# A change to a kernel

A Trainium2 kernel in raw Bass. Each change is traced through the code before it is run; then its result is given, and at the end why.

## The inputs

The reference program's inputs, by name, type and shape:

~~~text
L0_attn_x: float32 [8, 512, 256]
L0_attn_ln_w: float32 [2, 256]
L0_attn_ln_b: float32 [2, 256]
L0_attn_in_proj_w: float32 [2, 1160, 256]
L0_attn_conv_w: float32 [2, 640, 4]
L0_attn_conv_b: float32 [2, 640]
L0_attn_dt_bias: float32 [2, 8]
L0_attn_A_log: float32 [2, 8]
L0_attn_D: float32 [2, 8]
L0_attn_rms_w: float32 [2, 512]
L0_attn_out_proj_w: float32 [2, 256, 512]
L0_ffn_gate_w: float32 [256, 8]
L0_ffn_gate_b: float32 [8]
L0_ffn_w1: float32 [8, 256, 2048]
L0_ffn_b1: float32 [8, 2048]
L0_ffn_w2: float32 [8, 1024, 256]
L0_ffn_b2: float32 [8, 256]
~~~

## The kernel

This version passes the check below. Parts that the changes do not touch are left out, as marked.

~~~python
from contextlib import ExitStack
import concourse.bass as bass
from concourse import mybir
F32 = mybir.dt.float32
F16 = mybir.dt.float16
I32 = mybir.dt.int32
U32 = mybir.dt.uint32
ALU = mybir.AluOpType
ACT = mybir.ActivationFunctionType
AX = mybir.AxisListType
P = 128
NB, T, D = 8, 512, 256
NK = T // P
KD = D // P
# ... lines 15 to 24 left out
NTOK = NB * T
NTILE = NTOK // P
W1N, W2N = KD * 2 * FF, NF * D
# ... lines 28 to 33 left out
QW = D + 3
W_OTHER, W_MORE, E_MIN = D, D + 1, D + 2
WB = 3
NJ = (2 * NTOK) // P + NE - 1
NJ += -NJ % WB
NJT = NJ + WB
LG = NK
CLEAR_STEPS = 10
CLEAR = (NJ - NTILE) // CLEAR_STEPS
assert CLEAR * CLEAR_STEPS == NJ - NTILE
# ... lines 44 to 58 left out
        self.eng, self.sem, self.base, self.per, self.n = eng, sem, per * unit, per, 0
# ... lines 60 to 110 left out
def build(nc, x, w_in, conv_w, conv_b, ln_w, ln_b, dt_bias, a_log, d_skip, rms_w, w_out,
          gate_w, gate_b, w_exp, b1, b2, out):
    h1 = nc.dram_tensor("h1", [NB, T, D], F32, kind="Internal").ap()
    hx = nc.dram_tensor("hx", [NB, T, D], F32, kind="Internal").ap()
    x1_rows = nc.dram_tensor("x1_rows", [NTOK, D], F32, kind="Internal").ap()
    queue = nc.dram_tensor("queue", [DUMMY + 4 * P, QW], F32, kind="Internal").ap()
    step_rows = nc.dram_tensor("step_rows", [2, NK * NH, P], F32, kind="Internal").ap()
    answer = nc.dram_tensor("answer", [NJ * P, D], F32, kind="Internal").ap()
    ctx = ExitStack()
    with ctx:
        def sb(name, shape, dt=F32):
            return ctx.enter_context(nc.sbuf_tensor(name, shape, dt))
        def sem(name):
            return ctx.enter_context(nc.semaphore(name))
# ... lines 125 to 133 left out
        route = sb("route", [P, NTILE, 2])
# ... lines 135 to 143 left out
        arena = sb("arena", [P, ARENA])
        def carver():
            at = [0]
            def carve(*shape, dt=F32, peek=False):
                n = 1
                for s in shape:
                    n *= s
                if dt is F16:
                    n //= 2
                ap = arena[:, at[0]:at[0] + n]
                assert at[0] + n <= ARENA, at[0] + n
                if not peek:
                    at[0] += n
                if dt is not F32:
                    ap = ap.bitcast(dt)
                if len(shape) == 2:
                    ap = ap.rearrange("p (a b) -> p a b", a=shape[0])
                elif len(shape) == 3:
                    ap = ap.rearrange("p (a b c) -> p a b c", a=shape[0], b=shape[1])
                elif len(shape) == 4:
                    ap = ap.rearrange("p (a b c d) -> p a b c d", a=shape[0], b=shape[1], c=shape[2])
                return ap
            return carve
        carve = carver()
        win = carve(2, 2, KD, DPROJ, dt=F16)
        hln = carve(2, NK, D)
        uT = carve(2, 2, KD, T, dt=F16)
        uf = carve(KD, T)
        acc = carve(2, T)
        xcT = carve(2, NCT, T)
        wout = carve(2, 2, NCT, D, dt=F16)
        cw, cb = carve(2, NC, TAPS), carve(2, NC)
        lnw, lnb = carve(MAMBA_UNITS + 1, KD), carve(MAMBA_UNITS + 1, KD)
        rmsw = carve(2, NCT)
        dtb, aneg, dsk = carve(2, NH), carve(2, NH), carve(2, NH)
        gw, gb = carve(KD, NE), carve(NE)
        hres = carve(2, NK, D)
        bT, cT = carve(2, T), carve(2, T)
        zs = carve(2, NK, DI)
        step_t, step_b = carve(2, P), carve(NK, NH * P)
        xs, dtx, xw, xd = carve(2, NH, HD), carve(2, NH, HD), carve(2, NH, HD), carve(2, NH, HD)
        decay, mix = carve(NH, P), carve(2, NH, P)
        bs = carve(2, NK, DS)
        ex = carve(2, 3, NK * NH)
        wdt = carve(2, NK, NH)
        wout_raw = [carve(NCT, D, peek=True)]
        y1, y2 = carve(2, NH, HD), carve(2, NH, HD)
        state, state_d = carve(2, NH, HD), carve(NH, HD)
        gT = carve(2, 2, NCT, P, dt=F16)
        junk = carve(DI)
        wout_raw.append(carve(NCT, D, peek=True))
        x1T = carve(KD, T)
        st6, mv, ve, rs, nm, nb = carve(NK, 6), carve(NK, 2), carve(NK), carve(NK), carve(NK), carve(NK)
        rst6, rmv, rve, rrs, rnm, rnb = carve(NK, 6), carve(NK, 2), carve(NK), carve(NK), carve(NK), carve(NK)
        ss, sve, srs = carve(2, NK), carve(NK), carve(NK)
        dtr, nab, e1, l1 = carve(NK, NH), carve(NK, NH), carve(NK, NH), carve(NK, NH)
        dt_s, a_s = carve(2, NK, NH), carve(2, NK, NH)
        logit, top8 = carve(NK, NE), carve(NK, 8)
        top_i, top_f = carve(NK, 8, dt=U32), carve(NK, 8)
        gap, p2 = carve(NK), carve(NK)
        oh1, oh2, oh = carve(NK, NE), carve(NK, NE), carve(NK, NE)
        pos, pick, base = carve(NK, NE), carve(2, NK, NE), carve(NK, NE)
        pw = carve(NK, 2)
        slot = carve(2, 2 * NK, dt=U32)
        win_raw = carve(2, KD, DPROJ, peek=True)
        g = carve(2, NH, HD)
        ob = carve(2, NK, D)
        x1b = carve(2, NK, QW)
        sgn, e_gt = carve(NK), carve(NK)
        carve = carver()
        w_raw = carve(WEX)
        w_split = carve(2, 2, WEX, dt=F16)
        b1a, b1v = carve(NE, 2 * NF), carve(NE, NF)
        b2a = carve(NE, D)
        xq = carve(WB, QW)
        e_tab, w_eq, w_row, b_row = carve(NJT), carve(WB), carve(WB), carve(WB, D)
        xh, xl = carve(WB, KD, P, dt=F16), carve(WB, KD, P, dt=F16)
        sg = carve(2, 4, P)
        acth, actl = carve(WB, NF, P, dt=F16), carve(WB, NF, P, dt=F16)
        yt = carve(WB, D)
        cnt, moved = carve(NE), carve(NE - 1)
        behind, shift = carve(NTILE, NE - 1), carve(NTILE)
        rows_u = carve(NTILE, 2)
        nt, end = carve(NE), carve(NE)
        tcmp = carve(NE, NTILE)
        j128 = carve(NTILE)
        cmp_, cmp_nt = carve(NJT, NE), carve(NJT, NE)
        ej, stj, usedj, tmpj = carve(NJT), carve(NJT), carve(NJT), carve(NJT)
        plan_f = carve(3 * NJT + 2 * NE + WB)
        plan_i = carve(3 * NJT + 2 * NE + WB, dt=I32)
        fst, fmv = carve(NB, LG, 6), carve(NB, LG, 2)
        fve, fsd, frs, fnb = carve(NB, LG), carve(NB, LG), carve(NB, LG), carve(NB, LG)
        total = carve(NTILE, D)
        rows_lh = carve(2, NTILE)
        slot_lh = carve(2, NTILE, dt=U32)
# ... lines 239 to 244 stand in the diff
        pm = ctx.enter_context(nc.psum_tensor("pm", [P, T], F32))
        py = ctx.enter_context(nc.psum_tensor("py", [P, T], F32))
        pz = ctx.enter_context(nc.psum_tensor("pz", [P, T], F32))
        CBT, IDENT4 = pe_[0][:, 0:P], pe_[1]
        CS, STEP, BTR = pm[:, 0:3 * NK * NH], pm[0:NK * NH, P:2 * P], pm[:, 0:NK * DS]
        OUT = pm[:, T - D:T]
        consts = sem("consts")
        params = sem("params")
        prepared = sem("prepared")
        hln_in = [sem("hln_in0"), sem("hln_in1")]
        hres_in = [sem("hres_in0"), sem("hres_in1")]
        ln_var = sem("ln_var")
        ln_rs = sem("ln_rs")
        ln_done = sem("ln_done")
        a_full = [sem("a_full0"), sem("a_full1")]
        a_free = [sem("a_free0"), sem("a_free1")]
        sp_in = sem("sp_in")
        sp_ln = sem("sp_ln")
        a_ready = sem("a_ready")
        acc_init = sem("acc_init")
        xc_done = sem("xc_done")
        pt_full, pt_free = sem("pt_full"), sem("pt_free")
        cs_full, ex_ready = sem("cs_full"), sem("ex_ready")
        btr_full, bs_ready = sem("btr_full"), sem("bs_ready")
        out_full, out_free = sem("out_full"), sem("out_free")
        cb_full = sem("cb_full")
        step_out = sem("step_out")
        step_in = [sem(f"step_in{k}") for k in range(NK)]
        scan_done = sem("scan_done")
        wdt_ready = sem("wdt_ready")
        m_done = sem("m_done")
        dtx_ready = sem("dtx_ready")
        xw_ready = sem("xw_ready")
        xd_ready = sem("xd_ready")
        y_full, y_free = sem("y_full"), sem("y_free")
        z_full, z_free = sem("z_full"), sem("z_free")
        s_ready = sem("s_ready")
        sd_ready = sem("sd_ready")
        ysum_ready = sem("ysum_ready")
        g_ready = sem("g_ready")
        ss_ready = sem("ss_ready")
        sve_ready, srs_ready = sem("sve_ready"), sem("srs_ready")
        ln_pow, r_pow = sem("ln_pow"), sem("r_pow")
        h_ready = sem("h_ready")
        stored = [sem("stored0"), sem("stored1")]
        hx_ready = sem("hx_ready")
        hx_out = [sem("hx_out0"), sem("hx_out1")]
        r_var, r_rs, x1_ready = sem("r_var"), sem("r_rs"), sem("x1_ready")
        gap_ready, p2_ready = sem("gap_ready"), sem("p2_ready")
        oh_ready = sem("oh_ready")
        slot_ready = sem("slot_ready")
        scattered = [sem("scattered0"), sem("scattered1")]
        c_dve1, c_dve2, c_dve3 = sem("c_dve1"), sem("c_dve2"), sem("c_dve3")
        c_act, c_prep, c_pool = sem("c_act"), sem("c_prep"), sem("c_pool")
        hop = sem("hop")
        plan_done = sem("plan_done")
        padded = sem("padded")
        w_raw_in = sem("w_raw_in")
        w_have = sem("w_have")
        bias_in = sem("bias_in")
        xh_ready, x_done = sem("xh_ready"), sem("x_done")
        high0 = sem("high0")
        bias_ready = sem("bias_ready")
        glu_done = [sem("glu_done0"), sem("glu_done1")]
        hi_done = [sem("hi_done0"), sem("hi_done1")]
        high_w = sem("high_w")
        uf_ready, ul_ready = sem("uf_ready"), sem("ul_ready")
        gh_ready = sem("gh_ready")
        late_w = sem("late_w")
        xq_in = [sem(f"xq_in{i}") for i in range(WB)]
        f_t_full, f_t_free = sem("f_t_full"), sem("f_t_free")
        f_full = [sem(f"f_full{i}") for i in range(4)]
        silu_done = [sem("silu_done0"), sem("silu_done1")]
        act_done = sem("act_done")
        o_full, o_ready = sem("o_full"), sem("o_ready")
        ans_out = [sem(f"ans_out{i}") for i in range(WB)]
# ... lines 321 to 326 stand in the diff
        f_scale = sem("f_scale")
        cleared = sem("cleared")
        slots_ready = sem("slots_ready")
        low_got = sem("low_got")
        out_done = sem("out_done")
        c_fin = sem("c_fin")
        N_PARAMS = 16
        N_CONSTS = 1
        GATE, VALUE, GLU = [pe_[0], pe_[1]], [pa[0], pa[1]], [pm, pz]
        def rows(dram, b):
            return dram[b].rearrange("(k p) d -> p k d", p=P)
        def over_p(ap, k=None):
            return ap.unsqueeze(2).to_broadcast([ap.shape[0], NH, HD])
        block = ctx.enter_context(nc.Block())
        @block.sync
        def _(sp):
            def turned(v):
                if v == 0:
                    return 1, 1
                return 0, 1 + 6 * v if v <= 10 else 69 + 8 * (v - 11)
            def load_hln(w):
                q = w % 2
                if w >= 2:
                    bank, fills = turned(w - 2)
                    sp.wait_ge(a_full[bank], fills)
                if w < NB:
                    sp.dma_start(hln[:, q], rows(x, w)).then_inc(hln_in[q], 16)
                else:
                    b = min(w - NB, NB - 1)
                    sp.wait_ge(stored[b % 2], 16 * (b // 2 + 1) + 16)
                    sp.dma_start(hln[:, q], rows(h1, b)).then_inc(hln_in[q], 16)
            load_hln(0)
            n_params = [0]
            def param(dst, src):
                sp.dma_start(dst, src).then_inc(params, 16)
                n_params[0] += 1
            for dst, src in ((lnw, ln_w), (lnb, ln_b)):
                param(dst[:, 0:NB], src[:, 0:1].to_broadcast([P, NB, KD]))
                param(dst[:, NB:2 * NB + 1], src[:, 1:2].to_broadcast([P, NB + 1, KD]))
            param(dtb, dt_bias.unsqueeze(0).to_broadcast([P, 2, NH]))
            param(aneg, a_log.unsqueeze(0).to_broadcast([P, 2, NH]))
            param(dsk, d_skip.unsqueeze(0).to_broadcast([P, 2, NH]))
            param(cw, conv_w)
            param(cb, conv_b)
            param(rmsw, rms_w)
            param(gw, gate_w.rearrange("(k p) e -> p k e", p=P))
            param(gb, gate_b.unsqueeze(0).to_broadcast([P, NE]))
            param(win_raw[:, 0], w_in[0].rearrange("(k p) n -> p k n", p=P))
            load_hln(1)
            param(wout_raw[0], w_out[0].rearrange("(k p) n -> p k n", p=P))
            param(wout_raw[1], w_out[1].rearrange("(k p) n -> p k n", p=P))
            param(win_raw[:, 1], w_in[1].rearrange("(k p) n -> p k n", p=P))
            assert n_params[0] == N_PARAMS
            load_hln(2)
            sp.wait_ge(consts, N_CONSTS)
            for s in range(2):
                row = DUMMY + (2 + s) * P
                sp.dma_start(queue[row:row + P, :], zeros[:, :]).then_inc(stored[s], 16)
            def store_steps(v):
                sp.wait_ge(ex_ready, v + 1)
                sp.dma_start(step_rows[v % 2], step_t[0:NK * NH, v % 2]).then_inc(step_out, 16)
                sp.wait_ge(step_out, 16 * (v + 1))
            def spread_steps(v, k):
                if v > 0:
                    sp.wait_ge(scan_done, 2 * (NK * (v - 1) + k + 1))
                sp.dma_start(step_b[:, k], step_rows[v % 2, k * NH:(k + 1) * NH].rearrange("h t -> (h t)").unsqueeze(0)
                             .to_broadcast([P, NH * P])).then_inc(step_in[k], 16)
            store_steps(0)
            for k in range(NK):
                spread_steps(0, k)
            for u in range(MAMBA_UNITS + 1):
                q = u % 2
                if u < MAMBA_UNITS:
                    at_least(sp, h_ready, u - 1)
                    if u >= 2:
                        sp.wait_ge(hx_out[q], 16 * (min(u - 2, NB - 2 + q) // 2 + 1))
                    sp.dma_start(hres[:, q], rows(x, u) if u < NB else rows(hx, u - NB)).then_inc(hres_in[q], 16)
                if 1 <= u <= NB:
                    sp.wait_ge(h_ready, u)
                    sp.dma_start(rows(h1, u - 1), ob[:, 1 - q]).then_inc(stored[1 - q], 16)
# ... lines 407 to 412 left out
                if 2 <= u < 2 + CLEAR_STEPS:
                    a, b = NTILE + (u - 2) * CLEAR, NTILE + (u - 1) * CLEAR
                    sp.dma_start(answer[a * P:b * P, :].rearrange("(j p) d -> p j d", p=P),
                                 zeros[:, 0:D].unsqueeze(1).to_broadcast([P, CLEAR, D])).then_inc(cleared, 16)
                if u > NB:
                    b = u - 1 - NB
                    sp.wait_ge(x1_ready, b + 1)
                    sp.dma_start(x1_rows[b * T:(b + 1) * T, :].rearrange("(k p) d -> p k d", p=P),
                                 x1b[:, 1 - q, :, 0:D]).then_inc(stored[1 - q], 16)
# ... lines 422 to 427 left out
            for e in range(NE):
                end_e = sp.value_load(plan_i[0:1, 3 * NJT + e:3 * NJT + e + 1], min_val=0, max_val=NTOK)
                sp.dma_start(queue[bass.ds(end_e + e * QROWS, P), :], zeros[:, :]).then_inc(padded, 16)
# ... lines 431 to 434 left out
            def load_rows(i, r):
                row = sp.value_load(plan_i[0:1, bass.ds(WB * i + r, 1)], min_val=0, max_val=DUMMY + (WB - 1) * P)
                sp.dma_start(xq[:, r % WB], queue[bass.ds(row, P), :]).then_inc(xq_in[r % WB], 16)
# ... lines 438 to 441 left out
            sp.dma_start(b2a, b2.unsqueeze(0).to_broadcast([P, NE, D])).then_inc(bias_in, 16)
            with sp.Fori(0, NJ // WB) as i:
                for r in range(WB):
# ... lines 445 to 449 left out
                    sp.dma_start(answer[bass.ds((WB * i + r) * P, P), :], yt[:, r]).then_inc(ans_out[r], 16)
            for b in range(NB):
                sp.wait_ge(f_out, b + 1)
                sp.dma_start(out[b * T:(b + 1) * T, :].rearrange("(k p) d -> p k d", p=P),
                             total[:, b * NK:(b + 1) * NK]).then_inc(out_done, 16)
            sp.wait_ge(out_done, 16 * NB)
        @block.tensor
        def _(pe):
# ... lines 458 to 792 left out
            for n in range(T // P):
                pe.transpose(IDENT4[:, n * P:(n + 1) * P], ident[:, :], ident[:, :])
            schedule(pe, prologue, first, plain, routed, final, epilogue)
            def part(p, hl, first, n):
                return w_split[:, bass.ds(p, 1), hl, first:first + n].rearrange("p a b -> p (a b)")
            def experts(i):
                v = pe.value_load(plan_i[0:1, bass.ds(i + 2 * NJT, 1)], min_val=0, max_val=1023)
# ... lines 800 to 828 left out
            def result(i, r, p):
                b = r % WB
                pe.wait_ge(o_ready, WB * i + (r + 1))
                for half in range(2):
                    pe.wait_ge(act_done, 2 * (WB * i + r) + half + 1)
                    passes = [(hl, a, f) for f in range(4 * half, 4 * half + 4) for hl, a in ((0, acth), (0, actl), (1, acth))]
                    for n, (hl, a, f) in enumerate(passes):
                        ins = pe.matmul(py[:, 0:D], a[:, b, f, :], part(p, hl, W1N + f * D, D),
# ... lines 837 to 857 left out
        def _(act_e):
# ... lines 859 to 863 left out
            def ln_out(st, name):
# ... lines 865 to 868 left out
                for dst in (uT[:, wq, 0, d, :], uf[:, d, :]):
                    ins = e.activation(dst, pa[bank][:, :], ACT.Identity,
                                       scale=lnw[:, bass.ds(w, 1), d], bias=lnb[:, bass.ds(w, 1), d])
# ... lines 872 to 939 left out
            def x1_apply(st):
# ... lines 941 to 946 left out
                for k in range(NK):
                    ins = e.activation(x1b[:, wq, k, 0:D], ob[:, wq, k, :], ACT.Identity, scale=rrs[:, k:k + 1],
# ... lines 949 to 1152 left out
            def gate(i, r, half, ex_):
# ... lines 1154 to 1157 left out
                for f in range(4):
                    ff = NF + 4 * half + f
                    ins = e.activation(sg[:, half, f, :], GATE[half][:, f * P:(f + 1) * P], ACT.Silu,
                                       bias=b1a[:, bass.ds(ex_, 1), ff], scale=1.0 / S1)
# ... lines 1162 to 1166 left out
            def tile(i, r):
                ex_ = e.value_load(plan_i[0:1, bass.ds(WB * i + (r + NJT), 1)], min_val=0, max_val=NE - 1)
# ... lines 1169 to 1175 left out
                e.activation(b_row[:, r], b2a[:, bass.ds(ex_, 1), :].rearrange("p o d -> p (o d)"), ACT.Copy,
# ... lines 1177 to 1188 left out
            def normalise(b):
                e.wait_ge(f_scale, b + 1)
                for k in range(LG):
                    row = total[:, b * LG + k]
# ... lines 1193 to 1200 left out
        def _(dve):
# ... lines 1202 to 1239 left out
            def taps(st, c, ch):
# ... lines 1241 to 1244 left out
                for s in range(1, TAPS):
                    ins = dve.scalar_tensor_tensor(acc[:, mq, s:T], pa[bank][:, 0:T - s],
                                                   cw[:, l, ct, TAPS - 1 - s:TAPS - s], acc[:, mq, s:T],
# ... lines 1248 to 1266 left out
            def scan(c):
                dve.wait_ge(step_in[c.k], 16 * (c.u + 1))
                flat = decay.rearrange("p h t -> p (h t)")
                for h in range(2):
                    at_least(dve, m_done, c.n)
                    dve.tensor_tensor_scan(flat[:, h * T:(h + 1) * T], step_b[:, c.k, h * T:(h + 1) * T], IDENT4[:, :],
# ... lines 1273 to 1341 left out
            def s3_place(st, ch):
# ... lines 1343 to 1345 left out
                total = pa[bank][:, NK * NE:2 * NK * NE].rearrange("p (k e) -> p k e", k=NK)
                dve.wait_ge(p2_ready, st.u - NB)
                prev = count
                for k in range(NK):
                    ins = dve.tensor_tensor(base[:, k, :], prev[:, :] if k == 0 else base[:, k - 1, :], total[:, k, :], ALU.add)
# ... lines 1351 to 1364 left out
                dve.tensor_copy(last_count[:, bass.ds(st.u - (NB + 1), 1)], base[:, NK - 1, NE - 1:NE])
                dve.tensor_copy(route[:, bass.ds(NK * (st.u - (NB + 1)), NK), :], pw)
# ... lines 1367 to 1542 left out
            def low_weights(l, done):
# ... lines 1544 to 1546 left out
                dve.tensor_tensor(wout[:, l, 1], wout_raw[l], wout[:, l, 0], ALU.subtract).then_inc(done, 1)
# ... lines 1548 to 1560 left out
            step(dve.tensor_scalar(j128, jrow[:, 0:NTILE], float(P), None, ALU.mult))
# ... lines 1562 to 1564 left out
            step(dve.tensor_tensor(tcmp, cnt.unsqueeze(2).to_broadcast([P, NE, NTILE]),
                                   j128.unsqueeze(1).to_broadcast([P, NE, NTILE]), ALU.is_gt))
# ... lines 1567 to 1600 left out
            for s in range(2):
                step(dve.tensor_tensor(behind, route[:, :, s].unsqueeze(2).to_broadcast([P, NTILE, NE - 1]),
                                       qbase[:, 1:NE].unsqueeze(1).to_broadcast([P, NTILE, NE - 1]), ALU.is_ge))
                step(dve.tensor_tensor(behind, behind, moved.unsqueeze(1).to_broadcast([P, NTILE, NE - 1]), ALU.mult))
# ... lines 1605 to 1609 left out
            dve.tensor_copy(slot_lh, rows_lh).then_inc(slots_ready, 1)
            step(dve.tensor_scalar(n7[0:1], last_count[0:1, :], qbase[0:1, NE - 1:NE], None, ALU.subtract))
            step(dve.tensor_tensor(cmp7[0:1], n7[0:1].unsqueeze(2).to_broadcast([1, NB, NTILE]),
                                   j128[0:1].unsqueeze(1).to_broadcast([1, NB, NTILE]), ALU.is_gt))
            step(dve.tensor_reduce(t7[0:1], cmp7[0:1], AX.X, ALU.add))
            step(dve.tensor_scalar(t7[0:1], t7[0:1], end[0:1, NE - 2:NE - 1], None, ALU.add))
            step(dve.tensor_tensor(cmpj[0:1], jrow[0:1, 0:NJ].unsqueeze(1).to_broadcast([1, NB, NJ]),
                                   t7[0:1].unsqueeze(2).to_broadcast([1, NB, NJ]), ALU.is_lt))
            for s in range(WB):
                ins = dve.tensor_reduce(need_f[0:1].rearrange("p (b s) -> p b s", s=WB)[:, :, s],
                                        cmpj[0:1].rearrange("p b (g s) -> p s b g", s=WB)[:, s], AX.X, ALU.add)
            step(ins)
            dve.tensor_copy(need_i[0:1], need_f[0:1]).then_inc(need_ready, 1)
            dve.sem_inc(o_ready, 1)
            def rows_low(i, r):
                dve.wait_ge(xh_ready, WB * i + (r + 1))
                dve.tensor_tensor(xl[:, r % WB].rearrange("p d t -> p (d t)"), pt[:, 0:KD * P],
                                  xh[:, r % WB].rearrange("p d t -> p (d t)"), ALU.subtract).then_inc(x_done, 1)
            def weigh_rows(i, r):
                j, b = WB * i + r, r % WB
                dve.wait_ge(xq_in[b], 16 * (i + (r // WB + 1)))
                dve.sem_inc(hop, 1)
                dve.scalar_tensor_tensor(w_eq[:, b:b + 1], xq[:, b, E_MIN:E_MIN + 1], e_tab[:, bass.ds(j, 1)],
                                         xq[:, b, W_MORE:W_MORE + 1], ALU.is_equal, ALU.mult).then_inc(w_half, 1)
                dve.wait_ge(w_half, j + 1)
                dve.tensor_tensor(w_row[:, b:b + 1], w_eq[:, b:b + 1], xq[:, b, W_OTHER:W_OTHER + 1],
                                  ALU.add).then_inc(w_ready, 1)
            def gated(i, r, half, ex_):
                j = WB * i + r
                dve.wait_ge(f_full[2 * half + 1], j + 1)
                dve.wait_ge(silu_done[half], j + 1)
                dve.sem_inc(hop, 1)
                for f in range(4):
                    ff = 4 * half + f
                    ins = dve.scalar_tensor_tensor(GLU[half][:, f * P:(f + 1) * P], VALUE[half][:, f * P:(f + 1) * P],
                                                   b1v[:, bass.ds(ex_, 1), ff], sg[:, half, f, :],
                                                   ALU.add, ALU.mult)
                ins.then_inc(glu_done[half], 1)
            def low_part(i, r, half):
                dve.wait_ge(hi_done[half], WB * i + (r + 1))
                dve.tensor_tensor(actl[:, r, 4 * half:4 * half + 4].rearrange("p f t -> p (f t)"), GLU[half][:, :],
                                  acth[:, r, 4 * half:4 * half + 4].rearrange("p f t -> p (f t)"),
                                  ALU.subtract).then_inc(act_done, 1)
            def tile(i, r):
                rows_low(i, r + 1)
                ex_ = dve.value_load(plan_i[0:1, bass.ds(WB * i + (r + NJT), 1)], min_val=0, max_val=NE - 1)
                for half in range(2):
                    gated(i, r, half, ex_)
                    if half == 0:
                        weigh_rows(i, r + 1)
                    low_part(i, r, half)
            def result(i, r, first):
                b = r % WB
                dve.wait_ge(b_ready, WB * i + (r + 1))
                dve.wait_ge(o_full, WB * i + (r + 1))
                if not first:
                    dve.wait_ge(ans_out[b], 16 * i)
                dve.sem_inc(hop, 1)
                dve.scalar_tensor_tensor(yt[:, b], py[:, 0:D], w_row[:, b:b + 1], b_row[:, b],
                                         ALU.mult, ALU.add).then_inc(o_ready, 1)
            rows_low(0, 0)
            weigh_rows(0, 0)
            dve.wait_ge(bias_in, 32)
            dve.tensor_scalar(b2a, b2a, S1 * S2, None, ALU.mult)
            dve.tensor_scalar(b1v, b1a[:, :, 0:NF], S1, None, ALU.mult).then_inc(bias_ready, 1)
            dve.wait_ge(bias_ready, 1)
            for r in range(WB):
                tile(0, r)
                if r > 0:
                    result(0, r - 1, True)
            tile(1, 0)
            result(0, WB - 1, True)
            for r in range(1, WB):
                tile(1, r)
                result(1, r - 1, False)
            with dve.Fori(2, NJ // WB) as i:
                for r in range(WB):
                    tile(i, r)
                    result(i - 1 if r == 0 else i, (r - 1) % WB, False)
            result(NJ // WB - 1, WB - 1, False)
            fin_steps = [0]
            def fin_step(ins):
                fin_steps[0] += 1
# ... lines 1693 to 1699 stand in the diff
                for k in range(LG):
                    ins = dve.bn_aggr(fmv[:, b, k], fst[:, b, k])
                fin_step(ins)
                dve.tensor_scalar(fve[:, b], fmv[:, b, :, 1], EPS, None, ALU.add).then_inc(f_var, 1)
            def scale_of(b):
                dve.wait_ge(f_rs, b + 1)
                fin_step(dve.reciprocal(frs[:, b], fsd[:, b]))
                dve.scalar_tensor_tensor(fnb[:, b], fmv[:, b, :, 0], -1.0, frs[:, b], ALU.mult, ALU.mult
                                         ).then_inc(f_scale, 1)
            spread_of(0)
            for b in range(1, NB):
                spread_of(b)
                scale_of(b - 1)
            scale_of(NB - 1)
        @block.gpsimd
        def _(pool):
            own = [0]
            def next_(ins):
                own[0] += 1
                ins.then_inc(c_pool, 1)
                pool.wait_ge(c_pool, own[0])
            next_(pool.memset(zeros[:, :], 0.0))
            for s in range(2):
                row = DUMMY + s * P
                pool.dma_start(queue[row:row + P, :], zeros[:, :]).then_inc(scattered[s], 16)
            pool.memset(step_t[0:NK * NH, :, 0:1], 0.0)
            next_(pool.memset(ones[:, :], 1.0))
            pool.memset(half_neg[:, :], -0.5)
            pool.iota(sign_i[:, :], [[0, NE // 2], [-2, 2]], base=1, channel_multiplier=0)
            pool.iota(jrow_i[:, :], [[1, NJT]], base=0, channel_multiplier=0)
            next_(pool.iota(jdum_i[:, :], [[0, NJT // WB], [P, WB]], base=DUMMY, channel_multiplier=0))
            pool.tensor_copy(sign[:, :], sign_i[:, :])
            pool.tensor_copy(jrow[:, :], jrow_i[:, :])
            next_(pool.tensor_copy(jdum[:, :], jdum_i[:, :]))
            pool.tensor_copy(iota_e[:, :], jrow[:, 0:NE])
            pool.tensor_scalar(qbase[:, :], jrow[:, 0:NE], float(QROWS), 0.0, ALU.mult, ALU.add)
            pool.tensor_scalar(count[:, :], jrow[:, 0:NE], float(QROWS), 0.0, ALU.mult, ALU.add)
            pool.affine_select(out=tri_le[:, :], in_=ones[:, :], compare_op=ALU.is_ge, fill=0.0, base=0,
                               pattern=[[1, P]], channel_multiplier=-1)
            pool.affine_select(out=tri_lt[:, :], in_=ones[:, :], compare_op=ALU.is_gt, fill=0.0, base=0,
                               pattern=[[1, P]], channel_multiplier=-1)
            pool.affine_select(out=tri_gt[:, :], in_=ones[:, :], compare_op=ALU.is_gt, fill=0.0, base=0,
                               pattern=[[-1, P]], channel_multiplier=1)
            next_(pool.affine_select(out=ident[:, :], in_=ones[:, :], compare_op=ALU.is_equal, fill=0.0, base=0,
                                     pattern=[[-1, P]], channel_multiplier=1))
            pool.sem_inc(consts, 1)
            def by_head(ap):
                return ap.unsqueeze(2).to_broadcast([ap.shape[0], NH, HD])
            def load_weights(e):
                for n in range(4):
                    if n > 0 and e > 0:
                        pool.wait_ge(w_raw_in, 16 * (4 * e + n))
                    a, b = n * WEX // 4, (n + 1) * WEX // 4
                    pool.dma_start(w_raw[:, a:b], w_exp[e, :, a:b]).then_inc(w_raw_in, 16)
            def first_weights():
                for s in range(2):
                    pool.wait_ge(a_free[s], LAST_HB)
                load_weights(0)
            def split(e):
                p = e % 2
                for n in range(4):
                    for a, b, scale in quarter(n):
                        raw, high, low = w_raw[:, a:b], w_split[:, p, 0, a:b], w_split[:, p, 1, a:b]
                        pool.tensor_scalar(high, raw, scale, 0.0, ALU.mult, ALU.add)
                        next_(pool.tensor_scalar(raw, raw, scale, 0.0, ALU.mult, ALU.add))
                        ins = pool.tensor_tensor(low, raw, high, ALU.subtract)
                next_(ins)
                pool.sem_inc(w_have, 1)
            def link(ins, done, before):
                ins.then_inc(done, 1)
                pool.wait_ge(done, before + 1)
            def u_low(w, wq, st, name):
                (bank, before), d = st.fill(name), int(name[2])
                pool.wait_ge(a_free[bank], before + 1)
                pool.tensor_tensor(uT[:, wq, 1, d, :], uf[:, d, :], uT[:, wq, 0, d, :], ALU.subtract
                                   ).then_inc(ul_ready, 1)
            def rsqrt_ln(w):
                pool.wait_ge(ln_var, w + 1)
                at_least(pool, ln_done, w)
                link(pool.tensor_tensor(rs, ve, half_neg[:, :], ALU.pow), ln_pow, w)
# ... lines 1780 to 1794 left out
            def scatter(m, mq, first, end_):
# ... lines 1796 to 1798 left out
                for n in range(first, end_):
                    pool.indirect_dma_start(queue, bass.IndirectOffsetOnAxis(ap=slot[:, mq, n:n + 1], axis=0),
# ... lines 1801 to 1926 left out
                old_state(c[1])
                add_xd(c[1])
                gated(c[1])
                old_state(c[2])
                x_w(c[2])
                scatter_before(st, 4, 5)
                rsqrt_x1(st)
                x_dt(c[2])
                x_d(c[2])
                scatter_before(st, 5, 6)
                add_xd(c[2])
                x_dt(c[3])
                x_d(c[3])
                gated(c[2])
                rsqrt_ln(st.u + 2)
                scatter_before(st, 6, 7)
                scatter_before(st, 7, 8)
                add_xd(c[3])
                gated(c[3])
                x_w(c[4])
                x_dt(c[4])
                x_d(c[4])
                u_low(st.u + 2, st.q, st, "ln0")
                u_low(st.u + 2, st.q, st, "ln1")
            def final(st):
                c = [Chunk(st, k) for k in range(NK)]
                end(st)
                first_weights()
                scatter_before(st, 0, 1)
                gated(c[0])
                scatter_before(st, 1, 2)
                x_w(c[1])
                x_dt(c[1])
                old_state(c[1])
                scatter_before(st, 2, 3)
                x_d(c[1])
                rsqrt_x1(st)
                add_xd(c[1])
                scatter_before(st, 3, 4)
                x_dt(c[2])
                gated(c[1])
                x_w(c[2])
                x_d(c[2])
                old_state(c[2])
                add_xd(c[2])
                gated(c[2])
                x_dt(c[3])
                x_d(c[3])
                add_xd(c[3])
                scatter_before(st, 4, 5)
                gated(c[3])
                scatter_before(st, 5, 6)
                scatter_before(st, 6, 7)
                scatter_before(st, 7, 8)
            def epilogue(st):
                end(st)
                scatter(NB - 2, 0, 0, 1)
                rsqrt_x1(st)
                scatter(NB - 2, 0, 1, 2)
                scatter(NB - 2, 0, 2, 3)
                scatter(NB - 2, 0, 3, 4)
                scatter(NB - 2, 0, 4, 5)
                scatter(NB - 2, 0, 5, 6)
                scatter(NB - 2, 0, 6, 7)
                scatter(NB - 2, 0, 7, 8)
                scatter(NB - 1, 1, 0, 2 * NK)
            rsqrt_ln(0)
            schedule(pool, prologue, first, plain, routed, final, epilogue)
            for e in range(1, NE):
                if e == 1:
                    pool.wait_ge(plan_done, 1)
                    for s in range(2):
                        pool.wait_ge(scattered[s], 16 * 2 * NK * (NB // 2) + 16)
                        pool.wait_ge(stored[s], 16 * NB + 16)
                    for b in range(WB):
                        pool.wait_ge(xq_in[b], 16)
                load_weights(e)
                if e >= 2:
                    end_e = pool.value_load(plan_i[0:1, 3 * NJT + NE + e - 2:3 * NJT + NE + e - 1], min_val=0, max_val=NJ)
                    pool.wait_ge(o_ready, end_e + 1)
# ... lines 2007 to 2019 stand in the diff
            pool.wait_ge(slots_ready, 1)
# ... lines 2021 to 2037 stand in the diff
    from concourse import mybir as _mybir
    from concourse.bass_utils import run_bass_kernel_spmd as _run
    def get(name):
        return _np.asarray(inputs["L0_" + name])
    def columns(a, tiles):
        a = a.reshape((a.shape[0], tiles, P) + a.shape[2:])
        return _np.moveaxis(a, 2, 0)
    def by_partition(a, tiles):
        return a.reshape(NE, tiles, P, -1).transpose(0, 2, 1, 3).reshape(NE, P, -1)
    laid = {
        "x": get("attn_x"),
        "w_in": get("attn_in_proj_w").transpose(0, 2, 1),
        "conv_w": columns(get("attn_conv_w"), NC),
        "conv_b": columns(get("attn_conv_b"), NC),
        "ln_w": columns(get("attn_ln_w"), KD),
        "ln_b": columns(get("attn_ln_b"), KD),
        "dt_bias": get("attn_dt_bias"),
        "a_log": get("attn_A_log"),
        "d_skip": get("attn_D"),
        "rms_w": columns(get("attn_rms_w"), NCT),
        "w_out": get("attn_out_proj_w").transpose(0, 2, 1),
        "gate_w": get("ffn_gate_w"),
        "gate_b": get("ffn_gate_b"),
        "w_exp": _np.concatenate([by_partition(get("ffn_w1"), KD), by_partition(get("ffn_w2"), NF)], axis=2),
        "b1": get("ffn_b1").reshape(NE, 2 * NF, P).transpose(2, 0, 1),
        "b2": get("ffn_b2"),
    }
    nc = _bacc.Bacc("TRN2", target_bir_lowering=False, num_devices=1)
    arrays, args = {}, []
    for name, a in laid.items():
        a = _np.ascontiguousarray(a)
        arrays[f"in_{name}"] = a
        args.append(nc.dram_tensor(f"in_{name}", a.shape, _mybir.dt.from_np(a.dtype), kind="ExternalInput").ap())
    args.append(nc.dram_tensor("out_0", (NTOK, D), F32, kind="ExternalOutput").ap())
    build(nc, *args)
    r = _run(nc, [arrays], core_ids=[0])
    return r.results[0]["out_0"].reshape(NB, T, D)
~~~

## The check

Each version is built for the chip and then run in the instruction-level simulator with its race detector on. The run must end, and the outputs must be finite and agree with the reference within bounds. A version can fail by a data race, a semaphore race, a deadlock, NaN or inf, wrong values, a read of memory that it has not written, or a refusal by the build. The simulator fills memory that was never written with NaN and refuses most reads of bytes that still belong to an earlier tile.

## Change 1, to the kernel above

~~~diff
--- before.py
+++ after.py
@@ -239,6 +239,7 @@
         n7, t7, need_f = carve(NB), carve(NB), carve(NB * WB)
         need_i = carve(NB * WB, dt=I32)
         cmp7, cmpj = carve(NB, NTILE), carve(NB, NJ)
+        high = carve(NTILE, D)
         pa = [ctx.enter_context(nc.psum_tensor(f"pa{i}", [P, T], F32)) for i in range(2)]
         pe_ = [ctx.enter_context(nc.psum_tensor(f"pe{i}", [P, T], F32)) for i in range(2)]
         pt = ctx.enter_context(nc.psum_tensor("pt", [P, T], F32))
@@ -321,6 +322,7 @@
         c_plan = sem("c_plan")
         need_ready = sem("need_ready")
         x1_back = sem("x1_back")
+        f_sum = sem("f_sum")
         got = [sem(f"got{b}") for b in range(NB)]
         f_var, f_rs, f_out = sem("f_var"), sem("f_rs"), sem("f_out")
         w_half, w_ready, b_ready = sem("w_half"), sem("w_ready"), sem("b_ready")
@@ -1693,7 +1695,12 @@
                 ins.then_inc(c_fin, 1)
                 dve.wait_ge(c_fin, fin_steps[0])
             def spread_of(b):
+                if b == 0:
+                    dve.wait_ge(x1_back, 16 * NB)
                 dve.wait_ge(got[b], 16 * LG)
+                rows_b = total[:, b * LG:(b + 1) * LG, :]
+                dve.tensor_tensor(rows_b, rows_b, high[:, b * LG:(b + 1) * LG, :], ALU.add).then_inc(f_sum, 1)
+                dve.wait_ge(f_sum, b + 1)
                 for k in range(LG):
                     ins = dve.bn_stats(fst[:, b, k], total[:, b * LG + k])
                 fin_step(ins)
@@ -2007,13 +2014,10 @@
                     pool.sem_inc(hop, 1)
                 pool.wait_ge(w_raw_in, 64 * (e + 1))
                 split(e)
-            for b in range(NB):
-                pool.dma_start(total[:, b * NK:(b + 1) * NK], x1_rows[b * T:(b + 1) * T, :].rearrange(
-                    "(k p) d -> p k d", p=P)).then_inc(x1_back, 16)
-            def add_rows(t, which, done):
-                pool.indirect_dma_start(total[:, t, :], None, answer,
-                                        bass.IndirectOffsetOnAxis(ap=slot_lh[:, which, t:t + 1], axis=0),
-                                        compute_op=ALU.add).then_inc(done, 16)
+            def get_rows(dst, t, which, done):
+                pool.indirect_dma_start(dst[:, t, :], None, answer,
+                                        bass.IndirectOffsetOnAxis(ap=slot_lh[:, which, t:t + 1], axis=0)
+                                        ).then_inc(done, 16)
             def wait_tiles(s, tiles):
                 pool.wait_ge(ans_out[s], 16 * tiles)
                 pool.sem_inc(hop, 1)
@@ -2021,17 +2025,19 @@
             for s in range(WB):
                 at = 3 * NJT + 2 * NE + s
                 wait_tiles(s, pool.value_load(plan_i[0:1, at:at + 1], min_val=1, max_val=NJ // WB))
-            pool.wait_ge(x1_back, 16 * NB)
             for t in range(NTILE):
-                add_rows(t, 0, low_got)
+                get_rows(total, t, 0, low_got)
             pool.wait_ge(need_ready, 1)
             for b in range(NB):
                 for s in range(WB):
                     wait_tiles(s, pool.value_load(need_i[0:1, b * WB + s:b * WB + s + 1], min_val=1, max_val=NJ // WB))
                 if b == 0:
                     pool.wait_ge(low_got, 16 * NTILE)
+                    for n in range(NB):
+                        pool.dma_start(total[:, n * NK:(n + 1) * NK], x1_rows[n * T:(n + 1) * T, :].rearrange(
+                            "(k p) d -> p k d", p=P), accum_op=ALU.add).then_inc(x1_back, 16)
                 for k in range(LG):
-                    add_rows(b * LG + k, 1, got[b])
+                    get_rows(high, b * LG + k, 1, got[b])
 def kernel(**inputs):
     import numpy as _np
     import concourse.bacc as _bacc
~~~

### Trace

1. The diff, in order.
 - Arena: `high = carve(NTILE, D)`, last in the second carver.
 - Semaphore `f_sum` is added.
 - Vector engine, `spread_of`: a wait on `x1_back` at b = 0, an add of `high` into `total`, and an increment and wait on `f_sum`.
 - Pool: the eight plain loads of `x1_rows` into `total` go. `add_rows` (accumulating gather) becomes `get_rows` (plain gather with a destination argument).
 - Pool: the wait `x1_back, 16 * NB` goes. The low gathers write `total`. Eight loads with `accum_op=ALU.add` are issued once `low_got` is full. The second gathers write `high`.

2. Does `high` fit? The carver asserts `at[0] + n <= ARENA`, and ARENA's line is left out, so a lower bound comes from the first carver, which passes. Constants: NTILE = 32. `f` runs over 8 values, so NF = 8 and FF = 1024. WEX is W1N + W2N = 4096 + 2048 = 6144. NE = 8 gives NJ = 71, rounded to 72, and 72 - 32 = 40 = 10 * 4, which agrees with the assert. NJT = 75.
 Second carver in floats: w_raw 6144, w_split 12288, b1a/b1v 192, b2a 2048, xq 777, e_tab to b_row 849, xh/xl 768, sg 1024, acth/actl 3072, yt 768: 27930. cnt to j128: 15 + 256 + 64 + 16 + 256 + 32 = 639, giving 28569. cmp_ and cmp_nt 1200, ej group 300, plans 488: 30557. fst to fnb 384: 30941. total 8192: 39133. rows_lh/slot_lh 128, n7 to need_i 64, cmp7/cmpj 832: 40157. With `high`: 48349 floats, 193396 bytes.

3. First carver, with NH = 8 (NH * P = 2T), HD = 64, DI = 512, NCT = 4, DS = 64 (BTR must stay below OUT at column 256), DPROJ = 1160, NC = 5. These are inferred from shapes. win 4640, hln 2048, uT 2048, uf 1024, acc 1024, xcT 4096, wout 2048: 16928. Parameters to gb 198: 17126. hres 2048, bT/cT 2048, zs 4096, step_t/step_b 4352: 29670. xs to xd 4096, decay/mix 3072, bs 512, ex 192, wdt 64: 37606. y1/y2 2048, state 1536, gT 1024, junk 512, x1T 1024: 43750. Small tables to slot about 752: 44502. g, ob, x1b, sgn, e_gt: 1024 + 2048 + 2072 + 8 = 5152, total 49654 floats. ARENA is at least that, and 48349 is 1305 floats (5220 bytes) less. The arena itself does not grow. The assert holds on these constants.

4. `high` occupies floats 40157 to 48349, over former `state`, `gT`, `junk`, `x1T`, `slot`, `g`, `ob` and part of `x1b`. Can a first-phase access still be open? The slowest readers are DMAs. `slot` and `x1b` are read by scatters, and `x1b` and `ob` by stores. Pool waits at e == 1 for `scattered[s], 16 * 2 * NK * (NB // 2) + 16` and `stored[s], 16 * NB + 16`. The latter is 144 = 16 * (1 zero fill + 4 h1 + 4 x1), every store. The hx stores: sync waits at u = 14 and 15 for `hx_out[q]` at 16 * 4 = 64, all four on each, before the queue rows it later loads. Pool waits `xq_in[b], 16`, which carries that order. Compute accesses to the region precede the routing plan and the expert tiles on every engine, and `high` is first written after `wait_tiles` on `ans_out`. Closed by those waits.

5. Names: `split(e)` assigns `high` inside its own function, and so stays local. The printed vector functions do not assign `high`. `total` in `s3_place` is local too.

6. First writer of `total` is now the low gather. Formerly it was the `x1_rows` load. The gather for tile t writes `total[:, t, :]`, 128 partitions by 256 floats, for t = 0, 15, 31: all 32 tiles are covered. No stale byte remains and none is needed, since the copy overwrites. `slots_ready` precedes the gathers, giving `slot_lh`. The `wait_tiles` calls before them are unchanged, so `answer` rows are as available as before. The removed `x1_back` wait protected an accumulation base, and no accumulate now happens at that place.

7. Accumulating loads: `pool.dma_start(total[:, n * NK:(n + 1) * NK], x1_rows..., accum_op=ALU.add)`. The Trainium skill's DMA page states that accumulation during DMA is legal from GpSimd only, and pool issues it, fp32 to fp32. Its warning is that an accumulate beside another access of the same bytes loses a write. Other accesses: low gathers are closed by `wait_ge(low_got, 16 * NTILE)` = 512, the full count of 32 gathers. The eight loads are disjoint: n = 0 takes tiles 0-3, n = 4 tiles 16-19, n = 7 tiles 28-31. Second gathers go to `high`. Each destination element is named once. The keyword itself is not shown elsewhere in the printed lines; indirect DMA uses `compute_op`. That leaves a small risk. `x1_rows` is in DRAM and complete by the `stored` wait of step 4.

8. Vector side, b = 0: waits `x1_back` 128 = 8 * 16, the full count, then `got[0]` 64 = 4 * 16. It reads `total` and `high` tiles 0-3, adds in place, and `f_sum` becomes 1, which it awaits. b = 4: `got[4]` 64, tiles 16-19, `f_sum` 5. b = 7: tiles 28-31, `f_sum` 8. For b > 0, is `total` ready with no new `x1_back` wait? The b = 0 wait was for all eight loads, each issued after all low gathers landed. `high` of block b is covered by `got[b]`. Shared semaphores with several DMAs in flight can mislead at partial counts, as the DMA page warns. Here each is awaited only at its full total, so no other increment can satisfy them.

9. Same-engine read after write: `bn_stats` reads what the add wrote. The VectorE page says the pipeline flush does not make that safe, and `dve.wait_ge(f_sum, b + 1)` closes it. In-place add with aligned input and output is elementwise; both inputs and the output are SBUF fp32 and start at partition 0.

10. ScalarE: `normalise(b)` waits `f_scale, b + 1`, raised by `scale_of(b)`, which follows `spread_of(b)` and its awaited add. Could it write `total` for block 0 while an accumulate into it is still in flight? No: the vector engine waited for `x1_back` first.

11. Cycle? The vector engine reaches `spread_of(0)` after its last `result`, so `ans_out` does not depend on the new wait. Pool at b = 0 needs `need_ready` (raised before the tiles), `ans_out` and `low_got`. It then issues x1 loads and the gathers without waiting for the vector engine. No cycle.

12. Value: (low + x1) + high, against (x1 + low) + high before. The first two terms commute, so the sums agree.

13. Weighing: no fault found. The riskiest new access is the accumulate into `total`, closed by `pool.wait_ge(low_got, 16 * NTILE)` before it and `dve.wait_ge(x1_back, 16 * NB)` after. The residue is the inferred arena size and the unseen keyword. The forecast is a pass.

Verdict before the run: it passes the check (chance of passing: 88 in 100).

### Result

The version passed the check.

## Why change 1 passed

A near version failed with a data race:

~~~text
RaceCondition: Single-core race (core 0)
WRITE(arena) without proper synchronization with prior op READ(arena) that updates stored0 to 144, but this WRITE only waited on stored0 >= 128. The prior op is SDMA packets on HWDGE queue of SP (qSPDynamicHW) engines 0,1,2,3,4,5,6,7,8,9,10,11,12,13,14,15 (#163 on engine 0).
Prior Instruction I-383 :  SP DMACopy wait:S[x1_ready]>=7 out=[dt.float32@x1_rows_set+786432:[[256, 128], [32768, 4], [1, 256]]] in=[dt.float32@arena_set+47574:[[50400, 128], [259, 4], [1, 256]]] queue=qSPDynamicHW mode=Copy oob_is_err=True cce_op=AluOpType.bypass single_packet=False ant_dge_precooked=True  update:S[stored0]+=16
[cut]
~~~

From that version to this one:

~~~diff
--- before.py
+++ after.py
@@ -234,5 +234,5 @@
         fst, fmv = carve(NB, LG, 6), carve(NB, LG, 2)
         fve, fsd, frs, fnb = carve(NB, LG), carve(NB, LG), carve(NB, LG), carve(NB, LG)
-        total, high = carve(NTILE, D), carve(NTILE, D)
+        total = carve(NTILE, D)
         rows_lh = carve(2, NTILE)
         slot_lh = carve(2, NTILE, dt=U32)
@@ -240,4 +240,5 @@
         need_i = carve(NB * WB, dt=I32)
         cmp7, cmpj = carve(NB, NTILE), carve(NB, NJ)
+        high = carve(NTILE, D)
         pa = [ctx.enter_context(nc.psum_tensor(f"pa{i}", [P, T], F32)) for i in range(2)]
         pe_ = [ctx.enter_context(nc.psum_tensor(f"pe{i}", [P, T], F32)) for i in range(2)]
~~~

The riskiest place is the ground under `high`. By recount it fills floats 40157 to 48349 of the arena, and `x1b` slot 0 starts at 47574. The store of `x1b` for block 6 may still be reading there. The first writes to `high` are the Pool gathers, issued after Pool's `pool.wait_ge(stored[s], 16 * NB + 16)`, which is 144, the last value of `stored0`. The arithmetic and waits of the new sum also hold: `low_got` reaches 512 before the accumulating loads, and `x1_back` 128 and `got[b]` 64 precede the add.

In the near version `high` followed `total` directly, so every later table moved up 8192 floats. `cmp7` then lay at 47517 to 47773 and `cmpj` at 47773 to 48349, over `x1b`. The message names the store I-383, reading from 47574 in a row of 50400, and a write that had waited only for `stored0 >= 128`. The writer is cut; it is likely the vector engine's `cmp7` step. Carved last, `high` leaves `cmp7` at 39325 and `cmpj` at 39581, clear of `x1b`.

The rule comes from the message: a write must be ordered after the DMA that reads those bytes, here by a wait for its full count. The Trainium skill's DMA page agrees that only the full increment shows completion.

On a chip. No chip run of this version is shown, and a pass in the simulator leaves that open.

The trace in hindsight. The forecast was right. Step 4 decided it: it placed `high` over `x1b` and closed the overlap with the `stored` wait at 144. The row of 50400 in the message confirms the arena is larger than the 49654 that step 3 inferred, and `x1b` ending at 49646 fits that sum. The pass also settles that the build accepts `accum_op`. Step 4's claim that compute accesses "precede the routing plan and the expert tiles on every engine" was asserted without a printed line, its reading of the hx stores rests on left-out lines, and step 10 rests partly on the left-out body of `normalise`. Step 3's shapes were inferred.

To carry over. When a buffer is added to an overlaid arena, compute its range and the range of every table carved after it, and check that the first writer of each is ordered, by its own wait or one carried from another engine, after the full count of any DMA that still reads the old bytes.
